# A change to a kernel

A Trainium2 kernel in Tile for eight cores. Each change is traced through the code before it is run; then its result is given, and at the end why.

## The inputs

From the reference program:

~~~python
kernel_name = 'mk_vit_tower_postln_d1_tok_img2048_r4_3fd0f7'
~~~

The reference program's inputs, by name, type and shape, before any split over the cores:

~~~text
x: bfloat16 [16, 256, 64, 2]
L0_tok_log_dt: bfloat16 [256]
L0_tok_log_w_real: bfloat16 [256, 64]
L0_tok_w_imag: bfloat16 [256, 64]
L0_attn_ln_w: bfloat16 [512]
L0_attn_ln_b: bfloat16 [512]
L0_attn_W_in: bfloat16 [512, 1536]
L0_attn_W_out: bfloat16 [512, 512]
L0_ffn_w1: bfloat16 [2048, 512]
L0_ffn_g1: bfloat16 [512]
L0_ffn_w2: bfloat16 [2048, 512]
L0_ffn_g2: bfloat16 [512]
L0_ffn_w3: bfloat16 [512, 2048]
L0_ffn_g3: bfloat16 [2048]
~~~

## The kernel

This version passes the check below.

~~~python
import math
import numpy as np
import concourse.tile as tile
from concourse import bass, mybir
from concourse.libnrt import PhysicalAddress, get_dma_mask_from_physical, logical_to_physical_core_id
F32 = mybir.dt.float32
BF16 = mybir.dt.bfloat16
F16 = mybir.dt.float16
I16 = mybir.dt.int16
Act = mybir.ActivationFunctionType
Alu = mybir.AluOpType
AX = mybir.AxisListType
GROUPS = [list(range(8))]
ALL = ("core_a", "core_b", "hbm")
MAGIC = float(1.5 * 2**23)
HALF = 1536.0
TWO_PI = 6.283185
def input_shard_spec():
    return {
        "x": (None, ALL, None, None),
        "L0_tok_log_dt": (ALL,),
        "L0_tok_log_w_real": (ALL, None),
        "L0_tok_w_imag": (ALL, None),
        "L0_ffn_w1": (ALL, None),
        "L0_ffn_w2": (ALL, None),
        "L0_ffn_w3": (None, ALL),
    }
def _rope_tables():
    d = np.arange(128) % 32
    inv = np.where(d < 16, 10000.0 ** (-(2.0 * (d // 2)) / 16.0), 0.0)
    ang = inv[:, None] * np.arange(256)[None, :]
    return np.concatenate([np.cos(ang), np.sin(ang)], 1).astype(np.float32)
def _const_blob(bf):
    eye = np.eye(128, dtype=np.float32)
    rot = np.zeros((128, 128), np.float32)
    swap = np.zeros((128, 128), np.float32)
    for f in range(128):
        swap[f ^ 1, f] = 1.0
        if f % 32 < 16:
            if f % 2 == 0:
                rot[f + 1, f] = -1.0
            else:
                rot[f - 1, f] = 1.0
    cols = [eye, 2.0 * eye, -eye, rot, swap, np.ones((128, 128), np.float32), _rope_tables()]
    blob = np.concatenate(cols, 1).astype(bf)
    idh = np.eye(128).astype(np.float16).view(np.uint16).view(bf)
    idh2 = (2.0 * np.eye(128)).astype(np.float16).view(np.uint16).view(bf)
    return np.concatenate([blob, idh, idh2], 1)
def _block_diag(bf):
    m = np.zeros((98, 32, 128), np.float32)
    for r in range(3):
        for h in range(32):
            m[32 * r + h, h] = np.arange(128)
    m[96:] = 1.0
    return m.astype(bf)
def _small_consts():
    sm = np.zeros((128, 48), np.float32)
    sm[0::2, 0] = 1.0
    sm[1::2, 0] = -1.0
    sm[:, 1] = -0.5
    sm[:, 2] = 0.5
    sm[:, 4:8] = 128.0 * np.arange(4)
    sm[:, 8:12] = np.arange(4)
    sm[:32, 16:48] = np.eye(32)
    return sm
def kernel(tc: tile.TileContext, ins: dict, outs: list) -> None:
    import ml_dtypes
    from contextlib import ExitStack
    nc = tc.nc
    out = outs[0]
    V, S, P, T = nc.vector, nc.scalar, nc.gpsimd, nc.tensor
    bf = ml_dtypes.bfloat16
    cblob = nc.inline_tensor(_const_blob(bf))
    cbd = nc.inline_tensor(_block_diag(bf))
    csm = nc.inline_tensor(_small_consts())
    phase = np.zeros((2, 2, 128), np.float32)
    phase[0, 1, :] = 192.0
    phase[1, 1, 0::2] = 0.25
    cph = nc.inline_tensor(phase.astype(bf))
    with ExitStack() as ctx:
        const = ctx.enter_context(tc.sbuf_pool(name="const", bufs=1))
        wts = ctx.enter_context(tc.sbuf_pool(name="wts", bufs=1))
        small_p = ctx.enter_context(tc.sbuf_pool(name="small", bufs=1))
        blob = const.tile([128, 6 * 128 + 512 + 256], BF16, name="blob")
        ident, ident2, nident, rot, swap, ones = (blob[:, i * 128 : (i + 1) * 128] for i in range(6))
        rope = [blob[:, 768:1024], blob[:, 1024:1280]]
        idh = blob[:, 1280:1408].bitcast(F16)
        idh2 = blob[:, 1408:1536].bitcast(F16)
        sm = const.tile([128, 48], F32, name="sm")
        mhalf = sm[:, 1:2]
        phalf = sm[:, 2:3]
        wtmp = ExitStack()
        wp = wtmp.enter_context(tc.sbuf_pool(name="wtmp", bufs=1, side="right"))
        ssm = ExitStack()
        sp = ssm.enter_context(tc.sbuf_pool(name="ssm", bufs=1))
        psa = ssm.enter_context(tc.psum_pool(name="psA", bufs=1))
        ldh = sp.tile([96, 1], BF16, name="ldh")
        prm = sp.tile([96, 2, 64], BF16, name="prm")
        bd = sp.tile([98, 32, 128], BF16, name="bd")
        L = sp.tile([98, 2, 64, 2], BF16, name="L")
        xc = sp.tile([128, 4, 128], BF16, name="xc")
        wraw = wp.tile([128, 3, 1024], BF16, name="wraw")
        wabs = wp.tile([128, 1024], BF16, name="wabs")
        w16 = wp.tile([128, 3, 1024], F16, name="w16")
        wT = wp.tile([128, 3, 1024], BF16, name="wT")
        onesf = wp.tile([128, 128], F32, name="onesf")
        thrice = lambda ap: ap.unsqueeze(0).to_broadcast([3, 32, ap.shape[-1]])
        nc.scalar.dma_start(out=ldh[:], in_=thrice(ins["L0_tok_log_dt"][:].unsqueeze(1)))
        nc.sync.dma_start(out=prm[:, 1, :], in_=thrice(ins["L0_tok_w_imag"][:, :]))
        nc.sync.dma_start(out=prm[:, 0, :], in_=thrice(ins["L0_tok_log_w_real"][:, :]))
        nc.gpsimd.dma_start(out=sm[:], in_=csm[:])
        nc.gpsimd.dma_start(out=L[96:98, :, :, :].rearrange("k e n p -> k e (n p)"), in_=cph[:])
        P.memset(onesf[:], 1.0)
        nc.sync.dma_start(out=bd[:, 0:16], in_=cbd[:, 0:16])
        nc.sync.dma_start(out=bd[:, 16:32], in_=cbd[:, 16:32])
        nc.sync.dma_start(out=xc[:].rearrange("q t j -> q t j"),
                          in_=ins["x"][:, :, :, :].rearrange("(t c) h n p -> (c h) t (n p)", t=4))
        nc.sync.dma_start(out=blob[:], in_=cblob[:])
        for k, (nm, j) in enumerate((("L0_ffn_w1", 2), ("L0_ffn_w2", 2), ("L0_ffn_w3", 4))):
            nc.sync.dma_start(out=wraw[:, k, :].rearrange("p (j d) -> p j d", j=j),
                              in_=ins[nm][:, :].rearrange("(j p) d -> p j d", p=128))
        winr = wp.tile([128, 4, 1536], BF16, name="winr")
        win = wts.tile([128, 4, 1536], BF16, name="win")
        wout = wts.tile([128, 4, 512], BF16, name="wout")
        lnwb = const.tile([128, 2, 4], BF16, name="lnwb")
        lnwbf = const.tile([128, 2, 4], F32, name="lnwbf")
        g12 = const.tile([128, 2, 512], BF16, name="g12")
        g3 = const.tile([128, 2048], BF16, name="g3")
        nc.sync.dma_start(out=winr[:], in_=ins["L0_attn_W_in"][:, :].rearrange("(a p) f -> p a f", p=128))
        nc.sync.dma_start(out=lnwb[:, 0, :], in_=ins["L0_attn_ln_w"][:].rearrange("(a p) -> p a", p=128))
        nc.sync.dma_start(out=lnwb[:, 1, :], in_=ins["L0_attn_ln_b"][:].rearrange("(a p) -> p a", p=128))
        nc.sync.dma_start(out=wout[:], in_=ins["L0_attn_W_out"][:, :].rearrange("(a p) f -> p a f", p=128))
        dth = sp.tile([96, 1], F32, name="dth")
        q4 = sp.tile([96, 4, 64], F32, name="q4")
        S.activation(dth[:], ldh[:], Act.Exp)
        S.activation(q4[:, 2, :], prm[:, 0, :], Act.Exp)
        tn = sp.tile([96, 2, 64], F32, name="tn")
        V.tensor_scalar(tn[:, 0, :], prm[:, 1, :], dth[:, 0:1], 1.0 / (2 * math.pi), op0=Alu.mult, op1=Alu.mult)
        V.tensor_scalar(tn[:, 1, :], tn[:, 0, :], MAGIC, -MAGIC, op0=Alu.add, op1=Alu.add)
        V.tensor_scalar(q4[:, 0, :], q4[:, 2, :], dth[:, 0:1], None, op0=Alu.mult)
        V.tensor_tensor(q4[:, 1, :], tn[:, 0, :], tn[:, 1, :], op=Alu.subtract)
        q4d = sp.tile([32, 4, 64, 2], F32, name="q4d")
        P.tensor_copy(q4[:, 3, :], prm[:, 1, :])
        P.tensor_copy(q4d[:], q4[0:32].unsqueeze(3).to_broadcast([32, 4, 64, 2]))
        hi = sp.tile([96, 2, 64], BF16, name="hi")
        r1 = sp.tile([96, 2, 64], F32, name="r1")
        mid = sp.tile([96, 2, 64], BF16, name="mid")
        r2 = sp.tile([96, 2, 64], F32, name="r2")
        V.tensor_copy(hi[:], q4[:, 0:2, :])
        V.tensor_tensor(r1[:], q4[:, 0:2, :], hi[:], op=Alu.subtract)
        V.tensor_copy(mid[:], r1[:])
        V.tensor_tensor(r2[:], r1[:], mid[:], op=Alu.subtract)
        for r, src in enumerate((hi, r1, r2)):
            rs = slice(32 * r, 32 * r + 32)
            V.tensor_copy(L[rs], src[rs].unsqueeze(3).to_broadcast([32, 2, 64, 2]))
        pb = psa.tile([128, 4, 32], F32, name="pb", tag="tr", bufs=2)
        for k in range(4):
            T.transpose(pb[:, k, :], q4d[:, k].rearrange("h n p -> h (n p)"), sm[:32, 16:48])
        b4 = sp.tile([128, 4, 32], F32, name="b4")
        V.tensor_copy(b4[:], pb[:])
        arn, tr_, wrn, wi = (b4[:, k, :] for k in range(4))
        eA = sp.tile([128, 32], F32, name="eA")
        th = sp.tile([128, 32], F32, name="th")
        am = sp.tile([128, 4, 32], F32, name="am")
        pmag = sp.tile([128, 4, 32], F32, name="pmag")
        inner = lambda ap: ap.unsqueeze(1).to_broadcast([128, 4, 32])
        P.tensor_tensor(am[:], inner(arn), sm[:, 4:8].unsqueeze(2).to_broadcast([128, 4, 32]), op=Alu.mult)
        with tc.high_priority():
            S.activation(eA[:], arn, Act.Exp, scale=-1.0)
            last_exp = S.activation(pmag[:], am[:], Act.Exp, scale=-1.0)
        sh = sp.tile([128, 32], F32, name="sh")
        sth = sp.tile([128, 32], F32, name="sth")
        t128 = sp.tile([128, 2, 32], F32, name="t128")
        V.tensor_scalar(t128[:, 0, :], tr_, 128.0, None, op0=Alu.mult)
        V.tensor_scalar(t128[:, 1, :], t128[:, 0, :], MAGIC, -MAGIC, op0=Alu.add, op1=Alu.add)
        V.tensor_tensor(t128[:, 0, :], t128[:, 0, :], t128[:, 1, :], op=Alu.subtract)
        ya = sp.tile([128, 2, 4, 32], F32, name="ya")
        V.tensor_tensor(ya[:, 0], inner(t128[:, 0, :]), sm[:, 8:12].unsqueeze(2).to_broadcast([128, 4, 32]), op=Alu.mult)
        V.tensor_scalar(ya[:, 1], ya[:, 0], 192.0, None, op0=Alu.add)
        V.tensor_scalar(ya[:, 0], ya[:, 0], 192.25, None, op0=Alu.add)
        pcs = sp.tile([128, 2, 4, 32], F32, name="pcs")
        sn = sp.tile([128, 32, 128], F16, name="sn")
        with tc.issue_after(last_exp.ins):
            S.activation(th[:], arn, Act.Tanh, scale=-0.5)
            S.activation(sh[:], tr_, Act.Sin, scale=TWO_PI / 2)
            S.activation(sth[:], tr_, Act.Sin, scale=TWO_PI)
            S.activation(pcs[:].rearrange("p k a h -> p (k a h)"),
                         ya[:].rearrange("p k a h -> p (k a h)").bitcast(I16)[:, 0::2], Act.Sin, scale=TWO_PI / 65536)
            for q in range(8):
                pe = psa.tile([128, 512], F32, name="pe", tag="pe", bufs=4)
                T.matmul(pe[:], lhsT=L[:, 1].rearrange("k n p -> k (n p)"),
                         rhs=bd[:, 4 * q : 4 * q + 4, :].rearrange("k h b -> k (h b)"), start=True, stop=True)
                last_sin = S.activation(sn[:, 4 * q : 4 * q + 4, :].rearrange("p h b -> p (h b)"),
                                        pe[:].bitcast(I16)[:, 0::2], Act.Sin, scale=TWO_PI / 65536)
        t12 = sp.tile([128, 2, 16, 32], F16, name="t12")
        pt = psa.tile([128, 512], BF16, name="pt", tag="tr", bufs=2)
        for t in range(4):
            T.transpose(pt[:, t * 128 : (t + 1) * 128], xc[:, t, :], ident)
        flat = lambda ap: ap.rearrange("p c h -> p (c h)")
        t1n = sp.tile([128, 512], BF16, name="t1n")
        V.tensor_copy(t1n[:], pt[:])
        P.tensor_copy(flat(t12[:, 0]), t1n[:])
        pt2 = psa.tile([128, 512], F32, name="pt2", tag="tr", bufs=2)
        T.matmul(pt2[:], lhsT=swap, rhs=t1n[:], start=True, stop=True)
        V.tensor_copy(flat(t12[:, 1]), pt2[:])
        G = sp.tile([128, 8, 32], F32, name="G")
        Er, Ei, Gr, Gi, D, tm, tm2, em1 = (G[:, i, :] for i in range(8))
        P.tensor_tensor(D, wrn, wrn, op=Alu.mult)
        P.tensor_tensor(tm2, wi, wi, op=Alu.mult)
        P.tensor_tensor(D, D, tm2, op=Alu.add)
        V.reciprocal(D, D)
        V.scalar_tensor_tensor(em1, eA[:], 1.0, th[:], op0=Alu.add, op1=Alu.mult)
        V.scalar_tensor_tensor(tm, sh[:], 2.0, sh[:], op0=Alu.mult, op1=Alu.mult)
        V.tensor_tensor(Ei, eA[:], sth[:], op=Alu.mult)
        V.tensor_tensor(tm, tm, eA[:], op=Alu.mult)
        V.tensor_tensor(Gr, Ei, wi, op=Alu.mult)
        V.tensor_tensor(Er, em1, tm, op=Alu.subtract)
        V.tensor_tensor(Gi, Ei, wrn, op=Alu.mult)
        V.tensor_tensor(tm, Er, wrn, op=Alu.mult)
        V.tensor_tensor(tm2, Er, wi, op=Alu.mult)
        V.tensor_tensor(Gr, Gr, tm, op=Alu.subtract)
        V.tensor_tensor(Gi, Gi, tm2, op=Alu.add)
        V.scalar_tensor_tensor(Gr, Gr, 2.0, D, op0=Alu.mult, op1=Alu.mult)
        V.scalar_tensor_tensor(Gi, Gi, -2.0, D, op0=Alu.mult, op1=Alu.mult)
        P.tensor_tensor(pcs[:], pcs[:], pmag[:].unsqueeze(1).to_broadcast([128, 2, 4, 32]), op=Alu.mult)
        Wc = sp.tile([128, 2, 4, 32], F32, name="Wc")
        tw = sp.tile([128, 2, 4, 32], F32, name="tw")
        Wb = sp.tile([128, 2, 4, 32], F16, name="Wb")
        Grb, Gib = inner(Gr), inner(Gi)
        P.tensor_tensor(Wc[:, 1], pcs[:, 1], Grb, op=Alu.mult)
        V.tensor_tensor(tw[:, 1], pcs[:, 0], Gib, op=Alu.mult)
        V.tensor_tensor(Wc[:, 0], pcs[:, 0], Grb, op=Alu.mult)
        V.tensor_tensor(tw[:, 0], pcs[:, 1], Gib, op=Alu.mult)
        V.scalar_tensor_tensor(Wb[:, 1], Wc[:, 1], -1.0, tw[:, 1], op0=Alu.mult, op1=Alu.subtract)
        V.tensor_tensor(Wc[:, 0], Wc[:, 0], tw[:, 0], op=Alu.subtract)
        V.tensor_scalar(Wb[:, 0], Wc[:, 0], sm[:, 0:1], None, op0=Alu.mult)
        Z = sp.tile([128, 2, 4, 16, 32], F16, name="Z")
        for a in range(4):
            for w in (1, 0):
                (P if w and a < 2 else V).tensor_tensor(
                    Z[:, w, a], t12[:, w], Wb[:, w, a, :].unsqueeze(1).to_broadcast([128, 16, 32]), op=Alu.mult)
        E = sp.tile([128, 32, 128], F16, name="E")
        mag = sp.tile([128, 32, 128], F16, name="mag")
        send = sp.tile([128, 16, 4, 32], F16, name="send")
        for q in range(8):
            hs = slice(4 * q, 4 * q + 4)
            pm = psa.tile([128, 512], F32, name="pm", tag="pe", bufs=4)
            last_pm = T.matmul(pm[:], lhsT=L[:, 0].rearrange("k n p -> k (n p)"),
                     rhs=bd[:, hs, :].rearrange("k h b -> k (h b)"), start=True, stop=True)
            with tc.issue_after(last_sin.ins):
                last_mag = S.activation(mag[:, hs, :].rearrange("p h b -> p (h b)"), pm[:], Act.Exp, scale=-1.0)
            V.tensor_tensor(E[:, hs, :], sn[:, hs, :], mag[:, hs, :], op=Alu.mult)
        for q in range(8):
            tag, bufs = (("px", 2), ("px", 2), ("pe", 4), ("pe", 4), ("pe", 4), ("pe", 4), ("tr", 2), ("tr", 2))[q]
            px = psa.tile([128, 4, 4, 16], F32, name="px", tag=tag, bufs=bufs)
            for hh in range(4):
                h = 4 * q + hh
                for w in range(2):
                    with tc.issue_after(last_pm.ins):
                        T.matmul(px[:, hh].rearrange("p a c -> p (a c)"), lhsT=E[:, h, :],
                                 rhs=Z[:, w, :, :, h].rearrange("p a c -> p (a c)"), start=w == 0, stop=w == 1,
                                 skip_group_check=True)
            o_, i_ = send[:, :, :, 4 * q : 4 * q + 4], px[:].rearrange("p h a c -> p c a h")
            if q in (2, 4, 5, 7):
                with tc.issue_after(last_mag.ins):
                    last_acopy = S.copy(o_, i_)
            else:
                last_send = V.tensor_copy(o_, i_)
        xg = wts.tile([128, 8, 256], F16, name="xg")
        with tc.collective(replica_groups=GROUPS, shared_outs=[xg[:]], sems=1) as cc:
            (recv,) = cc.sems
            inc = cc.remote_dma_broadcast_einops(
                xg[:], send[:].rearrange("p (s c) a h -> p s (c a h)", s=8), remote_sem=recv,
                rearrange="R P S F -> S P R F")
            cc.wait_inc(recv, inc, acquire=[xg[:]])
        ssm.close()
        wsum = wp.tile([128, 3], F32, name="wsum")
        wall = wp.tile([128, 8, 3], F32, name="wall")
        with tc.issue_after(last_send.ins):
            V.tensor_copy(lnwbf[:], lnwb[:])
            for a in range(4):
                V.tensor_scalar(win[:, a, :], winr[:, a, :], lnwbf[:, 0, a : a + 1], None, op0=Alu.mult)
            V.tensor_reduce(wsum[:, 2:3], wraw[:, 2, :], axis=AX.X, op=Alu.add, apply_absolute_value=True)
        with tc.issue_after(last_acopy.ins):
            for k in range(2):
                last_abs = S.activation(wabs[:], wraw[:, k, :], Act.Abs, accum_out=wsum[:, k : k + 1])
        with tc.collective(replica_groups=GROUPS, shared_outs=[wall[:]], sems=1) as cc:
            (recv,) = cc.sems
            inc = cc.remote_dma_broadcast_einops(wall[:], wsum[:], remote_sem=recv, repeat="R p f -> S p R f")
            cc.wait_inc(recv, inc, acquire=[wall[:]])
        nc.sync.dma_start(out=g12[:, 0, :], in_=ins["L0_ffn_g1"][:].unsqueeze(0).to_broadcast([128, 512]))
        nc.sync.dma_start(out=g12[:, 1, :], in_=ins["L0_ffn_g2"][:].unsqueeze(0).to_broadcast([128, 512]))
        nc.sync.dma_start(out=g3[:], in_=ins["L0_ffn_g3"][:].unsqueeze(0).to_broadcast([128, 2048]))
        xv = xg[:].rearrange("p r (c a h) -> p c a r h", c=2, a=4)
        qz = ctx.enter_context(tc.sbuf_pool(name="qz", bufs=2, reuse_waits="tile"))
        att = ExitStack()
        ap_ = att.enter_context(tc.sbuf_pool(name="att", bufs=1, reuse_waits="tile"))
        aw = att.enter_context(tc.sbuf_pool(name="attw", bufs=2, reuse_waits="tile"))
        psb = ctx.enter_context(tc.psum_pool(name="psB", bufs=1, reuse_waits="tile"))
        spares = []
        def bank(shape, dt, name):
            if spares:
                spares.append(spares.pop(0))
                n = math.prod(shape[1:])
                dims = " ".join(f"d{i}" for i in range(1, len(shape)))
                sizes = {f"d{i}": shape[i] for i in range(1, len(shape))}
                return spares[-1][:].bitcast(dt)[:, 0:n].rearrange(f"p ({dims}) -> p {dims}", **sizes)
            return psb.tile(shape, dt, name=name, tag="bank", bufs=8)
        qr = ap_.tile([128, 4, 512], BF16, name="qr")
        vt = ap_.tile([128, 8, 2, 4, 33], BF16, name="vt")
        P.memset(vt[:, :, :, :, 32:33], 1.0)
        def x2_into(ps, tt_i, stop):
            for a in range(4):
                T.matmul(ps[:, a * 128 : (a + 1) * 128], lhsT=xc_[:, a, tt_i * 128 : tt_i * 128 + 128],
                         rhs=idh2, start=(a == 0), stop=stop and a == 3, skip_group_check=True)
        def rstd_of(dst, var, eps, n=1):
            V.tensor_scalar(dst, var, eps, None, op0=Alu.add)
            P.tensor_tensor(dst, dst, mhalf if n == 1 else mhalf.to_broadcast([128, n]), op=Alu.pow)
        brow = ap_.tile([1, 1536], BF16, name="brow")
        pbrs = {}
        def bias_row(j):
            pbrs[j] = bank([128, 512], F32, "pbr")
            for a in range(4):
                T.matmul(pbrs[j][0:1, :], lhsT=lnwb[:, 1, a : a + 1], rhs=winr[:, a, j * 512 : j * 512 + 512],
                         start=a == 0, stop=a == 3)
        for j in range(2):
            bias_row(j)
            with tc.issue_after(last_abs.ins):
                S.copy(brow[:, j * 512 : j * 512 + 512], pbrs.pop(j)[0:1, :])
        pos_ = lambda ap: ap.rearrange("p (c r h) -> p c r h", c=2, r=8)
        pmu = bank([128, 512], F32, "pmu")
        for a in range(4):
            last_mu = T.matmul(pmu[:], lhsT=ones, rhs=xv[:, :, a], start=a == 0, stop=a == 3)
        with tc.issue_after(last_mu.ins):
            bias_row(2)
        mu = ap_.tile([128, 512], F16, name="mu")
        S.activation(mu[:], pmu[:], Act.Copy, scale=1.0 / 512)
        xc_ = ap_.tile([128, 4, 512], F16, name="xcen")
        wall3 = wts.tile([128, 8, 3, 1024], BF16, name="wall3")
        sq = wall3[:, 0, 0:2, :].rearrange("p k (e f) -> p (k e) f", e=2)
        for a in range(4):
            V.tensor_tensor(pos_(xc_[:, a, :]), xv[:, :, a], pos_(mu[:]), op=Alu.subtract)
            last_sq = S.activation(sq[:, a, :], xc_[:, a, :], Act.Square)
        wtot = wp.tile([128, 3], F32, name="wtot")
        smean = small_p.tile([128, 3], F32, name="smean")
        thr = small_p.tile([128, 2, 3], F32, name="thr")
        def weight_scale():
            V.tensor_reduce(wtot[:], wall[:].rearrange("p r k -> p k r"), axis=AX.X, op=Alu.add)
            ps_s = bank([128, 3], F32, "ps_s")
            T.matmul(ps_s[:], lhsT=onesf[:], rhs=wtot[:], start=True, stop=True)
            V.tensor_scalar(smean[:], ps_s[:], 1.0 / (2048 * 512), None, op0=Alu.mult)
            V.tensor_scalar(thr[:, 0, :], smean[:], 1e-8, 2.0 * math.atanh(0.5), op0=Alu.add, op1=Alu.mult)
            V.reciprocal(thr[:, 1, :], thr[:, 0, :])
            with tc.issue_after(last_sq.ins):
                S.copy(brow[:, 1024:1536], pbrs.pop(2)[0:1, :])
        lnp = small_p.tile([128, 2, 3], F32, name="lnp")
        warm = small_p.tile([128, 1], F32, name="warm")
        atn = small_p.tile([128, 3], F32, name="atn")
        def atanh_scale():
            S.activation(lnp[:, 0, :], smean[:], Act.Ln, bias=1.0, scale=1.0)
            S.activation(lnp[:, 1, :], smean[:], Act.Ln, bias=1.0, scale=-1.0)
            S.activation(warm[:], lnp[:, 0, 0:1], Act.Exp)
            with tc.issue_after(order["diag"].ins):
                V.tensor_tensor(atn[:], lnp[:, 0, :], lnp[:, 1, :], op=Alu.subtract)
        w1T, w2T = (wall3[:, :, k, :].rearrange("p r (a f) -> p r a f", a=4) for k in range(2))
        w3T = wall3[:, :, 2, :].rearrange("p r (a f) -> p r a f", a=2)
        kk = ap_.tile([128, 4, 512], BF16, name="kk")
        tabs = ap_.tile([128, 2, 512], BF16, name="tabs")
        veps = ap_.tile([128, 4], F32, name="veps")
        diag = ap_.tile([128, 2, 4, 128], F16, name="diag")
        srow = ap_.tile([1, 512], BF16, name="srow")
        rt = ap_.tile([128, 4], F32, name="rt")
        two = lambda ap: ap.rearrange("p (b s) -> p b s", b=2)
        order = {}
        def variance():
            pvar = bank([128, 4], F32, "pvar")
            for i in range(4):
                for a in range(4):
                    T.matmul(pvar[:, i : i + 1], lhsT=sq[:, a, i * 128 : i * 128 + 128], rhs=ones[:, 0:1], start=a == 0,
                             stop=a == 3, skip_group_check=True)
            order["veps"] = V.tensor_scalar(veps[:], pvar[:], 1.0 / 512, 1e-5, op0=Alu.mult, op1=Alu.add)
            P.tensor_tensor(rt[:], veps[:], mhalf.to_broadcast([128, 4]), op=Alu.pow)
        def diagonals():
            with tc.issue_after(order["w16"].ins):
                V.tensor_tensor(veps[:], veps[:], rt[:], op=Alu.mult)
                for k, src in enumerate((rt, veps)):
                    for i in range(4):
                        order["diag"] = V.tensor_scalar(diag[:, k, i, :], idh, src[:, i : i + 1], None, op0=Alu.mult)
        def spread_rstd():
            prs = bank([128, 512], F32, "prs")
            T.matmul(prs[:], lhsT=ones, rhs=diag[:, 0].rearrange("p i t -> p (i t)"), start=True, stop=True)
            for k in range(2):
                order["tabs"] = V.tensor_tensor(two(tabs[:, k, :]), rope[k].unsqueeze(1).to_broadcast([128, 2, 256]), two(prs[:]),
                                op=Alu.mult)
        def std_row():
            pst = bank([128, 512], F32, "pst")
            T.matmul(pst[0:1, :], lhsT=ones[:, 0:1], rhs=diag[:, 1].rearrange("p i t -> p (i t)"), start=True, stop=True)
            order["srow"] = S.copy(srow[:], pst[0:1, :])
        raw = {}
        def qk_tile(f, part):
            if part < 2:
                raw["k", f] = bank([128, 512], F32, "pq")
            pq = raw["k", f]
            for a in ((0, 1, 2, 3), (0, 1), (2, 3))[part]:
                T.matmul(pq[:], lhsT=win[:, a, f * 128 : (f + 1) * 128], rhs=xc_[:, a, :], start=a == 0, stop=False)
        def qk_bias(f):
            pq = raw.pop(("k", f))
            T.matmul(pq[:], lhsT=brow[:, f * 128 : f * 128 + 128], rhs=srow[:], start=False, stop=True)
            q0 = aw.tile([128, 512], BF16, name="q0", bufs=3)
            S.copy(q0[:], pq[:])
            return lambda: qk_rot(f, q0)
        def qk_rot(f, q0):
            pr = bank([128, 512], F32, "pr")
            T.matmul(pr[:], lhsT=rot, rhs=q0[:], start=True, stop=True)
            q1 = aw.tile([128, 512], BF16, name="q1")
            q2 = aw.tile([128, 512], BF16, name="q2")
            (V if f in (4, 0, 3) else P).tensor_tensor(two(q2[:]), two(q0[:]), two(tabs[:, 0, :]), op=Alu.mult)
            V.tensor_tensor(two(q1[:]), two(pr[:]), two(tabs[:, 1, :]), op=Alu.mult)
            V.tensor_tensor((kk if f >= 4 else qr)[:, f % 4, :], q1[:], q2[:], op=Alu.add)
        ctxq = ap_.tile([128, 8, 2, 128], BF16, name="ctxq")
        sc = 1.0 / math.sqrt(32.0)
        def ternary(k):
            with tc.issue_after(order["tabs" if k else "veps"].ins):
                V.tensor_scalar(w16[:, k, :], wraw[:, k, :], thr[:, 1, k : k + 1], HALF, op0=Alu.mult, op1=Alu.add)
                order["w16"] = V.tensor_scalar(w16[:, k, :], w16[:, k, :], HALF - 1.0, HALF + 1.0, op0=Alu.max, op1=Alu.min)
        def ternary_turn(k):
            pw = bank([128, 1024], F16, "pw")
            nj, na = (2, 4) if k < 2 else (4, 2)
            for a in range(na):
                for j in range(nj):
                    T.transpose(pw[:, (a * nj + j) * 128 : (a * nj + j + 1) * 128],
                                w16[:, k, (j * na + a) * 128 : (j * na + a + 1) * 128], idh)
            S.activation(wT[:, k, :], pw[:], Act.Copy, bias=-HALF)
        pTs = {}
        recs = ap_.tile([128, 8, 2, 4, 1], F32, name="recs")
        keep = lambda name, shape, dt: [[qz.tile(shape, dt, name=f"{name}{w}_{i}", bufs=1) for w in range(2)] for i in range(4)]
        hg_all, xt_all = keep("hg", [128, 512], F32), keep("xt", [128, 4, 128], BF16)
        def scores(ps, kv, qv, start, stop):
            for kc in range(2):
                for h in range(4):
                    hs = slice(32 * h, 32 * h + 32)
                    T.matmul(ps[h][:, kc, :], lhsT=kv[hs, kc * 128 : kc * 128 + 128], rhs=qv[hs, :], start=start, stop=stop,
                             skip_group_check=True)
        def stage_exp(u):
            b, g = divmod(u, 4)
            ps = [bank([128, 2, 256], F32, f"ps{h}") for h in range(4)]
            scores(ps, kk[:, g, b * 256 : b * 256 + 256], qr[:, g, b * 256 : b * 256 + 256], True, True)
            pTs[u] = []
            for h in range(4):
                p_ = aw.tile([128, 2, 256], BF16, name="pT", bufs=10)
                S.activation(p_[:], ps[h][:], Act.Exp, scale=sc)
                pTs[u].append(p_)
        def shifted(j):
            kqj = aw.tile([128, 2, 256], BF16, name="kqj")
            V.tensor_copy(kqj[:, 0, :], kk[:].rearrange("p g (b k) -> p (g b) k", b=2)[:, bass.ds(j, 1), :].rearrange("p o k -> p (o k)"))
            V.tensor_copy(kqj[:, 1, :], qr[:].rearrange("p g (b q) -> p (g b) q", b=2)[:, bass.ds(j, 1), :].rearrange("p o q -> p (o q)"))
            kj, qj = kqj[:, 0, :], kqj[:, 1, :]
            vj = vt[:, bass.ds(j, 1)].rearrange("p o k h d -> p (o k) h d")
            cj = ctxq[:, bass.ds(j, 1)].rearrange("p o c f -> p (o c) f")
            mx = aw.tile([128, 2, 4], BF16, name="mx")
            ps1 = [bank([128, 2, 256], F32, f"ps1{h}") for h in range(4)]
            scores(ps1, qj, kj, True, True)
            for h in range(4):
                V.tensor_reduce(mx[:, :, h], ps1[h][:], axis=AX.X, op=Alu.max)
            ps2 = [bank([128, 2, 256], F32, f"ps2{h}") for h in range(4)]
            pT = []
            for h in range(4):
                hs = slice(32 * h, 32 * h + 32)
                for kc in range(2):
                    T.matmul(ps2[h][:, kc, :], lhsT=kj[hs, kc * 128 : kc * 128 + 128], rhs=qj[hs, :], start=True, stop=False,
                             skip_group_check=True)
                    for qc in range(2):
                        T.matmul(ps2[h][:, kc, qc * 128 : qc * 128 + 128], lhsT=mx[:, qc, h : h + 1].to_broadcast([128, 128]),
                                 rhs=nident, start=False, stop=True, skip_group_check=True)
                p_ = aw.tile([128, 2, 256], BF16, name="pT", bufs=10)
                S.activation(p_[:], ps2[h][:], Act.Exp, scale=sc)
                pT.append(p_)
            for qc in range(2):
                rec = aw.tile([128, 4, 1], F32, name="rec")
                context(pT, qc, vj, cj[:, qc, :], rec[:])
        def stage_ctx(u, qc):
            b, g = divmod(u, 4)
            context(pTs[u], qc, vt[:, 2 * g + b], ctxq[:, 2 * g + b, qc, :], recs[:, u, qc])
        def context(pT, qc, v, dst, rec):
            pc = bank([128, 4, 33], F32, "pc")
            for h in range(4):
                for kc in range(2):
                    T.matmul(pc[:, h, :], lhsT=pT[h][:, kc, qc * 128 : qc * 128 + 128], rhs=v[:, kc, h, :],
                             start=kc == 0, stop=kc == 1, skip_group_check=True)
            V.reciprocal(rec, pc[:, :, 32:33])
            V.tensor_tensor(dst.rearrange("p (h d) -> p h d", h=4), pc[:, :, 0:32], rec.to_broadcast([128, 4, 32]),
                            op=Alu.mult)
        h1 = wts.tile([128, 4, 512], F32, name="h1")
        mv1 = small_p.tile([128, 4, 4], F32, name="mv1")
        scal = small_p.tile([128, 4, 40], F32, name="scal")
        state = [dict() for _ in range(4)]
        cTs, pos = {}, {}
        def project(i):
            pt_ = bank([128, 512], BF16, "ptc")
            for g in range(4):
                T.transpose(pt_[:, g * 128 : g * 128 + 128], ctxq[:, 2 * g + i // 2, i % 2, :], ident)
            cT = aw.tile([128, 512], BF16, name="cT")
            S.copy(cT[:], pt_[:])
            cTs[i] = cT
        col_of = lambda i: lambda j, n=1: scal[:, i, j : j + n]
        def residual(i):
            po = bank([128, 512], F32, "po")
            x2_into(po, i, False)
            for g in range(4):
                T.matmul(po[:], lhsT=cTs[i][:, g * 128 : g * 128 + 128], rhs=wout[:, g, :], start=False, stop=g == 3,
                         skip_group_check=True)
            pos[i] = po
            st = aw.tile([128, 6], F32, name="st2")
            V.bn_stats(st[:], po[:])
            V.bn_aggr(mv1[:, i, 0:2], st[:])
            rstd_of(mv1[:, i, 2:3], mv1[:, i, 1:2], 1e-5)
        def norm(i):
            V.scalar_tensor_tensor(mv1[:, i, 3:4], mv1[:, i, 0:1], -1.0, mv1[:, i, 2:3], op0=Alu.mult, op1=Alu.mult)
            S.activation(h1[:, i, :], pos[i][:], Act.Identity, bias=mv1[:, i, 3:4], scale=mv1[:, i, 2:3])
            col = col_of(i)
            V.tensor_scalar(col(0), mv1[:, i, 1:2], mv1[:, i, 2:3], mv1[:, i, 2:3], op0=Alu.mult, op1=Alu.mult)
            V.tensor_scalar(col(0), col(0), 1e-8, 1e-8, op0=Alu.add, op1=Alu.mult)
            P.tensor_tensor(col(0), col(0), phalf, op=Alu.pow)
        def gains(i):
            for w in range(2):
                (V if i < 1 or w and i < 2 else P).tensor_tensor(hg_all[i][w][:], h1[:, i, :], g12[:, w, :], op=Alu.mult)
        def gains_after(i):
            with tc.issue_after(zpow[0].ins):
                gains(i)
        def steps(i):
            col = col_of(i)
            for w in range(2):
                V.tensor_reduce(col(2 + w), hg_all[i][w][:], axis=AX.X, op=Alu.max, apply_absolute_value=True)
            V.tensor_scalar(col(4, 2), col(2, 2), col(0), 1.0 / 127.0, op0=Alu.max, op1=Alu.mult)
            V.reciprocal(col(8, 2), col(4, 2))
        def dequant(i):
            col = col_of(i)
            V.reciprocal(col(1), col(0))
            V.tensor_scalar(col(10, 2), col(4, 2), col(1), 0.5e-4, op0=Alu.mult, op1=Alu.mult)
            V.tensor_tensor(col(10, 2), col(10, 2), atn[:, 0:2], op=Alu.mult)
            V.tensor_tensor(col(22), col(11), col(11), op=Alu.mult)
            V.reciprocal(col(23), col(22))
            V.tensor_scalar(col(23), col(23), 1e-16, None, op0=Alu.mult)
        def quant_x2(i):
            col = col_of(i)
            xqT = []
            for w in range(2):
                xq = qz.tile([128, 512], F16, name=f"xq{w}", bufs=1)
                V.tensor_scalar(xq[:], hg_all[i][w][:], col(8 + w), HALF, op0=Alu.mult, op1=Alu.add)
                pt = bank([128, 512], F16, "ptq")
                for a in range(4):
                    T.transpose(pt[:, a * 128 : a * 128 + 128], xq[:, a * 128 : a * 128 + 128], idh)
                xt = xt_all[i][w]
                S.activation(xt[:].rearrange("p a t -> p (a t)"), pt[:], Act.Copy, bias=-HALF)
                xqT.append(xt)
            state[i].update(col=col, xqT=xqT)
        hhs, hg3s, hqs = {}, {}, {}
        def up(i, n):
            up_mm(i, n)
            up_post(i, n)
        pabs = {}
        def up_mm(i, n):
            xqT = state[i]["xqT"]
            pab = pabs.setdefault((i, n), [])
            for w, wt in enumerate((w1T, w2T)):
                if len(pab) < 2:
                    pab.append(bank([128, 512], F32, f"pu{w}"))
                for a in range(4):
                    T.matmul(pab[w][:], lhsT=xqT[w][:, a, :], rhs=wt[:, 2 * n : 2 * n + 2, a, :], start=a == 0, stop=a == 3)
        late = []
        def flush_max():
            while late:
                dst, src = late.pop(0)
                V.tensor_reduce(dst, src, axis=AX.X, op=Alu.max, apply_absolute_value=True)
        def up_post(i, n):
            if n == 0:
                hhs[i] = fw1.tile([128, 2048], BF16, name="hh")
                hg3s[i] = fw1.tile([128, 2048], BF16, name="hg3")
            col, hh, hg3, pab = state[i]["col"], hhs[i], hg3s[i], pabs[i, n]
            ns = slice(n * 512, n * 512 + 512)
            sl = fw1.tile([128, 512], F32, name="sl", bufs=3)
            S.activation(sl[:], pab[0][:], Act.Silu, scale=col(10))
            V.tensor_tensor(hh[:, ns], sl[:], pab[1][:], op=Alu.mult)
            junk = fw1.tile([128, 512], BF16, name="junk", bufs=1)
            S.activation(junk[:], hh[:, ns], Act.Square, accum_out=col(12 + n))
            (V if n == 3 else P).tensor_tensor(hg3[:, ns], hh[:, ns], g3[:, ns], op=Alu.mult)
            flush_max()
            late.append((col(16 + n), hg3[:, ns]))
        def v_tile(i, part):
            if part < 2:
                raw["v", i] = bank([128, 512], F32, "pv")
            pv = raw["v", i]
            for a in ((0, 1, 2, 3), (0, 1), (2, 3))[part]:
                T.matmul(pv[:], lhsT=xc_[:, a, i * 128 : (i + 1) * 128], rhs=win[:, a, 1024:1536], start=a == 0, stop=False)
        def v_bias(i):
            pv = raw.pop(("v", i))
            T.matmul(pv[:], lhsT=srow[:, i * 128 : i * 128 + 128], rhs=brow[:, 1024:1536], start=False, stop=True)
            S.activation(vt[:, i // 2 :: 2, i % 2, :, 0:32], pv[:].rearrange("p (g h d) -> p g h d", g=4, d=32),
                         Act.Copy, scale=rt[:, i : i + 1])
        rots = {}
        step = {
            "V": v_tile,
            "K": qk_tile,
            "k": lambda i, n: rots.update({i: qk_bias(i)}),
            "v": lambda i, n: v_bias(i),
            "L": lambda i, n: variance(),
            "w": lambda i, n: weight_scale(),
            "s": lambda i, n: std_row(),
            "a": lambda i, n: atanh_scale(),
            "D": lambda i, n: diagonals(),
            "l": lambda i, n: spread_rstd(),
            "R": lambda i, n: rots.pop(i)(),
            "q": lambda i, n: ternary(i),
            "W": lambda i, n: ternary_turn(i),
            "S": lambda i, n: stage_exp(i),
            "C": stage_ctx,
            "P": lambda i, n: project(i),
            "B": lambda i, n: residual(i),
            "H": lambda i, n: norm(i),
            "G": lambda i, n: gains(i),
            "X": lambda i, n: steps(i),
            "E": lambda i, n: dequant(i),
            "Q": lambda i, n: quant_x2(i),
            "M": up_mm,
            "A": up_post,
            "U": up,
        }
        def run(plan):
            for p in plan.split():
                step[p[0]](int(p[1]), int(p[2]))
        run("K40 w00 L00 K00 q00 D00 a00 V00 l00 V11 s00 V12 q10 K51 k40 k00 K52 R40 v00 R00 W00 v10 k50 q20 W10 K10 k10 W20 S00")
        with tc.collective(replica_groups=GROUPS, shared_outs=[wall3[:]], sems=1) as cc:
            d = wall3[:].rearrange("p r k f -> p r (k f)")
            inc = cc.remote_dma_broadcast_einops(d, wT[:].rearrange("p k f -> p (k f)"), remote_sem=cc.sems[0],
                                                 repeat="R p f -> S p R f")
            cc.wait_inc(cc.sems[0], inc, acquire=[wall3[:]])
        wtmp.close()
        fw1 = ctx.enter_context(tc.sbuf_pool(name="fw1", bufs=2, side="right", reuse_waits="tile"))
        run("R50 R10 C00 K60 k60 K20 k20 S10 C01 R60 R20 C10 K70 k70 C11 K30 k30 S20 R70 R30 C20 V20 v20 C21 S30 V30 v30 C30")
        run("C31 S40 P00 B00 C40 C41 P10 S50 H00 G00 C50 B10 C51 S60 X00 Q00 C60 C61 S70 M00 H10 E00 C70 C71")
        okel = small_p.tile([128, 64], BF16, name="okel")
        oks = small_p.tile([128, 64], BF16, name="oks")
        flag = small_p.tile([128, 2], F32, name="flag")
        flagi = small_p.tile([128, 1], mybir.dt.int32, name="flagi")
        rall = recs[:].rearrange("p u c h o -> p (u c h o)")
        V.tensor_scalar(oks[:], rall, math.exp(60.0), None, op0=Alu.is_le)
        V.scalar_tensor_tensor(okel[:], rall, math.exp(-60.0), oks[:], op0=Alu.is_ge, op1=Alu.mult)
        pk = bank([128, 64], F32, "pk")
        T.matmul(pk[:], lhsT=ones, rhs=okel[:], start=True, stop=True)
        V.tensor_reduce(flag[:, 0:1], pk[:], axis=AX.X, op=Alu.add)
        V.tensor_scalar(flagi[:], flag[:, 0:1], 8192.0, None, op0=Alu.not_equal)
        run("G10 X10 Q10 E10 M01")
        redo = nc.values_load(flagi[0:1, 0:1])
        with tc.If(redo != 0):
            spares.extend([bank([128, 512], F32, f"spare{i}") for i in range(4)])
            with tc.For_i(0, 8) as j:
                shifted(j)
            run("P00 B00 H00 G00 X00 Q00 P10 B10 H10 G10 X10 Q10 M00 E00 E10 M01")
            spares.clear()
        run("A00 P20 A01 P30 M02 B20 A02 B30")
        att.close()
        fw = ctx.enter_context(tc.sbuf_pool(name="ffw", bufs=2, reuse_waits="tile"))
        og = ctx.enter_context(tc.sbuf_pool(name="og", bufs=1))
        oall = og.tile([128, 8, 4, 512], BF16, name="oall")
        outv = out[:, :, :].rearrange("(r c) (k p) d -> p r (c k) d", r=8, k=2)
        zpow = {}
        def scales(i):
            col, hg3 = state[i]["col"], hg3s[i]
            flush_max()
            V.tensor_reduce(col(20), col(12, 4), axis=AX.X, op=Alu.add)
            V.scalar_tensor_tensor(col(24), col(20), 1e-8 / 2048, col(23), op0=Alu.mult, op1=Alu.add)
            zpow[i] = P.tensor_tensor(col(24), col(24), phalf, op=Alu.pow)
            V.tensor_reduce(col(21), col(16, 4), axis=AX.X, op=Alu.max)
            V.tensor_scalar(col(25), col(21), col(24), 1.0 / 127.0, op0=Alu.max, op1=Alu.mult)
            V.reciprocal(col(27), col(25))
            hq = fw.tile([128, 2048], F16, name="hq")
            hqs[i] = (hq, fw.tile([128, 16, 128], BF16, name="hqT", bufs=3))
            for u in range(2):
                V.tensor_scalar(hq[:, 1024 * u : 1024 * u + 1024], hg3[:, 1024 * u : 1024 * u + 1024], col(27), HALF,
                                op0=Alu.mult, op1=Alu.add)
            V.reciprocal(col(26), col(24))
            V.tensor_scalar(col(28), col(25), col(26), 0.5e-4, op0=Alu.mult, op1=Alu.mult)
            V.tensor_tensor(col(28), col(28), atn[:, 2:3], op=Alu.mult)
        def scales_now(i):
            flush_max()
            with tc.high_priority():
                scales(i)
        def turn(i, u):
            hq, hqT = hqs[i]
            pt = bank([128, 1024], F16, "pth")
            for k in range(8):
                T.transpose(pt[:, k * 128 : k * 128 + 128], hq[:, (8 * u + k) * 128 : (8 * u + k + 1) * 128], idh)
            dst = hqT[:, 8 * u : 8 * u + 8, :].rearrange("p k t -> p (k t)")
            S.activation(dst, pt[:], Act.Copy, bias=-HALF)
        pys = {}
        def to_first(cc, i, zo):
            for arm in tc.SwitchCoreId([mybir.EngineType.Pool, mybir.EngineType.SP], n=512):
                rank = arm.logical % 8
                dst = logical_to_physical_core_id(arm.logical - rank, arm.node_id_4, trn_type="TRN2")
                free = get_dma_mask_from_physical(arm.pa.phys, dst)
                engines = [e for e in range(16) if free >> e & 1]
                pa = PhysicalAddress.from_phys(dst)
                if rank:
                    cc.remote_dma(oall[:, rank, i, :], zo[:], remote_sem=cc.sems[i], pid=pa.pnc, routing_id=arm.pa.rid,
                                  dma_engine_mask=sum(1 << e for e in engines[:8]))
                else:
                    nc.sync.dma_start(out=outv[:, 0, i, :], in_=zo[:])
                    cc.wait_inc(cc.sems[i], 56, acquire=[oall[:, 1:8, i, :]])
                    nc.sync.dma_start(out=outv[:, 1:8, i, :], in_=oall[:, 1:8, i, :])
        def down(i, u):
            col, hqT = col_of(i), hqs[i][1]
            w = 256 if i == 3 else 512
            halves = [slice(a, a + w) for a in range(0, 512, w)]
            if u == 0:
                pys[i] = [bank([128, w], F32, f"py{n}") for n in range(len(halves))]
            else:
                z = fw.tile([128, 512], F32, name="z")
                stz = fw.tile([128, 2, 6], F32, name="stz")
            for n, hs in enumerate(halves):
                py = pys[i][n]
                for k in range(8 * u, 8 * u + 8):
                    T.matmul(py[:], lhsT=hqT[:, k, :], rhs=w3T[:, k // 2, k % 2, hs], start=k == 0, stop=k == 15)
                if u:
                    V.scalar_tensor_tensor(z[:, hs], py[:], col(28), h1[:, i, hs], op0=Alu.mult, op1=Alu.add)
                    V.bn_stats(stz[:, n, :], z[:, hs])
            if u == 0:
                return
            V.bn_aggr(col(35, 2), stz[:, 0 : len(halves), :].rearrange("p n s -> p (n s)"))
            rstd_of(col(37), col(36), 1e-5)
            zo = fw.tile([128, 512], BF16, name="zo")
            V.tensor_scalar(zo[:], z[:], col(35), col(37), op0=Alu.subtract, op1=Alu.mult)
            if i < 1:
                inc = cc.remote_dma_broadcast_einops(oall[:, :, i, :], zo[:], remote_sem=cc.sems[i],
                                                     repeat="R p f -> S p R f")
                cc.wait_inc(cc.sems[i], inc, acquire=[oall[:, :, i, :]])
                nc.sync.dma_start(out=outv[:, :, i, :], in_=oall[:, :, i, :])
            else:
                to_first(cc, i, zo)
        step.update({"G": lambda i, n: gains_after(i), "Z": lambda i, n: scales_now(i), "T": turn, "Y": down})
        run("M03 H20 A03 M10 Z00 A10 G20 M11 H30 T00 A11 X20 T01 M12 A12 Q20 G30 M13 A13 E20 X30 E30 Z10")
        with tc.collective(replica_groups=GROUPS, shared_outs=[oall[:, :, i, :] for i in range(4)], sems=4) as cc:
            run("Y00 Y01 Q30 U20 T10 T11 U21 U22 U23 Z20 Y10 U30 T20 T21 U31 U32 U33 Z30 Y11 Y20 T30 Y21 T31 Y30 Y31")
~~~

## The check

Each version is built for the chip and then run in the instruction-level simulator with its race detector on. The run must end, and the outputs must be finite and agree with the reference within bounds. A version can fail by a data race, a semaphore race, a deadlock, NaN or inf, wrong values, a read of memory that it has not written, or a refusal by the build. The simulator fills memory that was never written with NaN and refuses most reads of bytes that still belong to an earlier tile. Tile gives a tile its slot at its first write; tiles of one tag take their slots in the order in which the code first writes them, while other ready work may be reordered; a deadlock over slots is found when the kernel is built. The race detector takes semaphore waits and drains, with what follows from them, as order. Queue order serves between TensorE's matmuls and transposes, except in the row-tile case below; on another engine it does not order a compute instruction's write after an earlier compute instruction's read, whatever the distance. It also counts as data races, when nothing orders them, two engines on one PSUM bank and 32-partition quadrant, reads included; two matmuls from different row tiles of one tiling mode into one bank and quadrant; and two Pool instructions in which different Q7 cores both read or both write the same 16 partitions, the cores being counted from each operand's start partition. A wait on an engine's compute instruction covers its earlier compute instructions. Most reads of SBUF or PSUM bytes last written under another tensor's name are refused, padding included.

## Change 1, to the kernel above

~~~diff
--- before.py
+++ after.py
@@ -447,7 +447,7 @@
             scores(ps, kk[:, g, b * 256 : b * 256 + 256], qr[:, g, b * 256 : b * 256 + 256], True, True)
             pTs[u] = []
             for h in range(4):
-                p_ = aw.tile([128, 2, 256], BF16, name="pT", bufs=10)
+                p_ = aw.tile([128, 2, 256], BF16, name="pT", bufs=16)
                 S.activation(p_[:], ps[h][:], Act.Exp, scale=sc)
                 pTs[u].append(p_)
         def shifted(j):
@@ -472,7 +472,7 @@
                     for qc in range(2):
                         T.matmul(ps2[h][:, kc, qc * 128 : qc * 128 + 128], lhsT=mx[:, qc, h : h + 1].to_broadcast([128, 128]),
                                  rhs=nident, start=False, stop=True, skip_group_check=True)
-                p_ = aw.tile([128, 2, 256], BF16, name="pT", bufs=10)
+                p_ = aw.tile([128, 2, 256], BF16, name="pT", bufs=16)
                 S.activation(p_[:], ps2[h][:], Act.Exp, scale=sc)
                 pT.append(p_)
             for qc in range(2):
@@ -636,8 +636,8 @@
             cc.wait_inc(cc.sems[0], inc, acquire=[wall3[:]])
         wtmp.close()
         fw1 = ctx.enter_context(tc.sbuf_pool(name="fw1", bufs=2, side="right", reuse_waits="tile"))
-        run("R50 R10 C00 K60 k60 K20 k20 S10 C01 R60 R20 C10 K70 k70 C11 K30 k30 S20 R70 R30 C20 V20 v20 C21 S30 V30 v30 C30")
-        run("C31 S40 P00 B00 C40 C41 P10 S50 H00 G00 C50 B10 C51 S60 X00 Q00 C60 C61 S70 M00 H10 E00 C70 C71")
+        run("R50 R10 C00 K60 k60 S40 C01 K20 k20 S10 R60 V20 C10 R20 C11 S50 K70 v20 k70 V30 K30 k30 S20 v30 R70 C40 R30 C41 C20 C21")
+        run("S30 C50 C51 C30 S60 C31 P00 B00 P10 S70 C60 H00 G00 C61 B10 C70 X00 H10 C71 Q00")
         okel = small_p.tile([128, 64], BF16, name="okel")
         oks = small_p.tile([128, 64], BF16, name="oks")
         flag = small_p.tile([128, 2], F32, name="flag")
@@ -648,8 +648,10 @@
         pk = bank([128, 64], F32, "pk")
         T.matmul(pk[:], lhsT=ones, rhs=okel[:], start=True, stop=True)
         V.tensor_reduce(flag[:, 0:1], pk[:], axis=AX.X, op=Alu.add)
-        V.tensor_scalar(flagi[:], flag[:, 0:1], 8192.0, None, op0=Alu.not_equal)
-        run("G10 X10 Q10 E10 M01")
+        checked = V.tensor_scalar(flagi[:], flag[:, 0:1], 8192.0, None, op0=Alu.not_equal)
+        run("M00 E00")
+        with tc.issue_after(checked.ins):
+            run("G10 X10 M01 Q10 E10")
         redo = nc.values_load(flagi[0:1, 0:1])
         with tc.If(redo != 0):
             spares.extend([bank([128, 512], F32, f"spare{i}") for i in range(4)])
~~~

### Trace

1. The diff, hunk by hunk.
- `stage_exp`: tag `pT` of pool `attw` goes from 10 to 16 slots of [128,2,256] BF16.
- `shifted`: the same tag and the same new count.
- Plans 2 and 3: reordered. Among others they touch tags `bank` (8), `q0` (3), `q1`/`q2`/`cT` (2) and `pT`, plus `kk`, `qr`, `vt`, `ctxq` and `recs`.
- Check part: `checked` names the write of `flagi`. M00 and E00 now come after it. G10 X10 M01 Q10 E10 sit in `issue_after(checked.ins)`, with M01 ahead of Q10.

2. Is any step lost or doubled?
- Old plans 2+3 hold K60 k60 K20 k20 K70 k70 K30 k30, V20 v20 V30 v30, R50 R10 R60 R20 R70 R30, S10..S70, all C, P00 P10 B00 B10 H00 H10 G00 X00 Q00 M00 E00.
- New plan 2 has C00 C01 C10 C11 C40 C41 C20 C21, and plan 3 has C50 C51 C30 C31 C60 C61 C70 C71. That is 16 contexts, so all 64 columns of `recs` are written before `rall` is read.
- S00 is in plan 1, S40 S10 S50 S20 in plan 2, S30 S60 S70 in plan 3: eight in all.
- Every K/k, V/v and R appears once. M00 and E00 appear in the new `run("M00 E00")`. Nothing is missing.

3. Does a `stage_exp` read `kk` or `qr` before its rotation is traced? The reads are `kk[:, g, b*256...]` and the same slice of `qr`, with g = u%4.
- S40 has g=0, filled by R40 and R00 in plan 1.
- S10 and S50 have g=1, filled by R50 and R10 at the head of plan 2.
- S20 and S60 have g=2. R60 and R20 both stand before S20.
- S30 and S70 have g=3. R70 and R30 end before C20, and S30 opens plan 3.
No read comes early.

4. Values: `v_bias(i)` writes `vt[:, i // 2 :: 2, i % 2, :, 0:32]`, and the context reads `vt[:, 2 * g + b]`. For b=0 that needs v00 and v10 (plan 1). For b=1 it needs v20 and v30. The first b=1 context is C40, which follows `v30 R70`. C50..C71 are later. The ones column comes from `P.memset`. This is closed by the plan order `v20 ... v30 R70 C40`.

5. `project(i)` reads `ctxq[:, 2 * g + i // 2, i % 2, :]`. P00 needs C00 C10 C20 C30, and P10 needs C01 C11 C21 C31. Plan 3 has C30 and C31 before P00. P20 and P30 remain in the later plan, after C70 and C71.

6. `pT` slots: can a stage need slots that only a later context frees? Live tiles, four per stage:
- S00: 4. S40 before C01: 8. C01 frees S00: 4.
- S10: 8. C11: 4. S50: 8. S20: 12 (S40, S50, S20).
- C41 frees S40: 8. C21 frees S20: 4. S30: 8. C51: 4.
- S60 while S30 is live: 8. C31: 4. S70: 8. C61: 4. C71: 0.
The peak is 12 of 16; ten slots would have been too few. Even in strict rotation, S20 takes S00's slots, S30 takes S40's (freed at C41), S60 takes S10's and S70 takes S50's (freed at C51). No cycle. In the redo loop each trip uses four, all read by its own contexts.

7. `q0`, three slots: k50 and k10 are live entering plan 2, and R50 and R10 free them. k60 k20: 2, then R60 and R20: 0. k70 k30: 2, then R70 and R30. The peak is 2. `cT` has P00 B00 P10 B10, one live at a time.

8. Banks: pv of V20 is held through C10, R20, C11, S50 and K70 until v20. If nothing were released that is 1+1+1+1+4+1 = 9 > 8, so does it cycle?
- The `pc` of C10 is freed by V work on it, and `pr` by the V multiply.
- The four `ps` are freed by Exp into free `pT` slots. None of these waits on v20.
- V30: pv 1, `pq` 1 until k30 (needs a free `q0`), then 4 for S20, then v30. That makes 6.
- `po` of B00 is held over P10, S70's 4, C60: 1+1+4+1 = 7, then H00 releases it. B10's is released by H10.
No held bank waits on a later bank it blocks.

9. Check part: `pk` needs a bank, is read by `V.tensor_reduce` and is freed. M00 then takes 2, M01 takes 2 and `ptq` takes 1, freed by the ScalarE copy. In the redo branch four spares join the 4 held by `pabs`, 8 in total. The rewrite there reuses `pabs`, because `len(pab) < 2` is false.

10. `issue_after(checked.ins)` ties VectorE work of G10 (w=1), X10, Q10 and E10 behind `checked`. Does `checked` depend on any of it? Its chain is `flag` <- `pk` <- `okel` <- `recs` <- contexts. C71's bank precedes all of them. `hg_all`, `xq` and `scal` of i=1 are not in that chain. M01 is TensorE work reading `state[0]`, set by Q00 in plan 3, so it is unaffected. There is no cycle.

11. Per-tile chains: G00 follows H00; X00 follows G00; Q00 follows X00 (`col(8)`); E00 reads `col(4,2)`, `col(0)` and `atn`, all earlier. For i=1: H10 in plan 3, then G10, X10, Q10, E10. The later A00 reads `col(10)` from E00.

12. Space, in bytes with 32-byte rounding.
- const 9472. wts 12288+4096+4096+49152+8192 = 77824. small 1184. qz 16384+8192+2048 = 26624.
- att 30144. attw 11456 + 16·1024 = 27840. The left side sums to 173088.
- The right side in plan 1 is wtmp: 6144+2048+6144+6144+512+12288+160 = 33440. The total is 206528.
- The Trainium skill's SBUF page gives about 208 KiB usable; about 6,300 remain.
- With fw1 (8192+8192+6144+1024 = 23552) the sum is 196640. It fits.

13. PSUM clashes: the four row tiles of `scores` go to separate banks `ps[h]`. Reordering only changes which slot a tile gets, and a reused slot waits for its reader. Tile serializes engine pairs on a bank. All Pool compute operands still start at partition 0. No value formula changes, and the score exponentials are the same.

14. Weighing: no early read, lost step, slot cycle or overflow appears. The riskiest access is S20's `pT` write while S40 and S50 are live, closed by `bufs=16`. Next is C40's read of `vt`, closed by v30 standing before it. The remaining doubt is unseen space reservations against the roughly 6,300 bytes, and scheduler detail over banks. The forecast is a pass.

Verdict before the run: it passes the check (chance of passing: 87 in 100).

### Result

The version passed the check.

## Why change 1 passed

A near version read memory that it had not written, or went out of bounds:

~~~text
concourse.bass_interp.WorkerFailure: Worker process crashed during simulation: 1 (exit code 1), 2 (exit code 1), 5 (exit code 1), 6 (exit code 1), 7 (exit code 1), 8 (exit code 1)
Worker 1 raised RuntimeError: Attempt to read data for sbuf tensor vt_432 (id: 58) accessed memory that's potentially conflicting with
- G_241 (line 206, id: 46)
(The other workers' errors are in this exception's `raised`, and on stderr.)
~~~

From that version to this one:

~~~diff
--- before.py
+++ after.py
@@ -637,5 +637,5 @@
         wtmp.close()
         fw1 = ctx.enter_context(tc.sbuf_pool(name="fw1", bufs=2, side="right", reuse_waits="tile"))
-        run("R50 R10 C00 K60 k60 S40 C01 K20 k20 S10 R60 V20 C10 R20 C11 S50 K70 v20 k70 C40 K30 k30 S20 R70 C41 R30 V30 v30 C20 C21")
+        run("R50 R10 C00 K60 k60 S40 C01 K20 k20 S10 R60 V20 C10 R20 C11 S50 K70 v20 k70 V30 K30 k30 S20 v30 R70 C40 R30 C41 C20 C21")
         run("S30 C50 C51 C30 S60 C31 P00 B00 P10 S70 C60 H00 G00 C61 B10 C70 X00 H10 C71 Q00")
         okel = small_p.tile([128, 64], BF16, name="okel")
~~~

The reordering could most easily have broken at the first context of the second batch. `stage_ctx` passes `vt[:, 2 * g + b]`, and `context` reads both chunks through `v[:, kc, h, :]`. For unit 4 (b=1, g=0) that is index 1. `v_bias` writes `vt[:, i // 2 :: 2, i % 2, :, 0:32]`, so index 1 gets chunk 0 from `v20` and chunk 1 from `v30`. The new plan reads `V30 K30 k30 S20 v30 R70 C40`, so both writes are traced before the read.

The near version had `v20 k70 C40` and reached `V30 v30` only after C41. C40 then read a chunk whose only written part was the ones column set by `P.memset`. Its remaining bytes still belonged to an older tile, and the message names the pair: `vt_432` read over `G_241`, a tile of the `ssm` pool closed by `ssm.close()`. Tile orders a read after writes already traced, and cannot order it after a write that the code issues later. That rule follows from the code and the tracing order; the refusal itself is the checker's rule.

The second place is the tag `pT`. At S20 the units S40, S50 and S20 hold 12 tiles, and `bufs=16` covers them.

On a chip. No chip run of this version is shown, and a pass in the simulator leaves that open.

The trace in hindsight. The forecast was right. Step 4 decided it: it matched the slice written by `v_bias` to the slice read by `stage_ctx` and found v30 before C40, which is exactly what the near version lacked. No step that the forecast needed is false. Step 6's remark that ten slots would have been too few holds only as a count of tiles live in code order: a write without a slot waits, other ready work such as C40 may go first, and no run with this plan and ten slots is shown. Recounted: 12 live `pT` tiles at the peak, 173088 bytes on the left, 206528 with the `wtmp` side, about 6,300 left of about 208 KiB. The pass settles the two doubts left in step 14: the space reservations fit, and the held banks form no cycle at build. Those two had rested on unseen behaviour of the allocator and scheduler. The redo branch's bank count in step 9 is from the code; whether a run takes that branch is not shown.

To carry over. When a hand-written plan string of pipeline steps is reordered, expand each step's slices, strided ones such as `i // 2 :: 2` included, and check that every chunk a consumer reads has its producer earlier in the string. Then recount the live tiles of each tag in the new order.
